# Mixture-of-experts tail of a post-norm decoder layer: residual scaling, the routed-expert loop, the final layer norm and the output store

A Trainium2 kernel in Tile, reviewed for correctness before it was run.

## The reference

~~~python
import numpy as np
import jax
import jax.numpy as jnp
def _softmax(x, axis=-1):
    return jax.nn.softmax(x, axis=axis)
def _gelu(x):
    return jax.nn.gelu(x, approximate=True)
def _silu(x):
    return jax.nn.silu(x)
def _sigmoid(x):
    return jax.nn.sigmoid(x)
def _layernorm(x, axis=-1, eps=1e-05):
    m = jnp.mean(x, axis=axis, keepdims=True)
    v = jnp.var(x, axis=axis, keepdims=True)
    return (x - m) / jnp.sqrt(v + eps)
def _scatter_add(tgt, idx, src, axis=0):
    return tgt.at[idx].add(src)
def _segment_sum(src, seg, n):
    return jax.ops.segment_sum(src, seg, n)
kernel_name = 'mk_decoder_postln_d1_seqx_r4_db32fb'
def setup_inputs(seed: int=0):
    np.random.seed(seed)
    _w = jnp.asarray
    def _rec_inputs():
        import jax
        import jax.numpy as jnp
        _rk = jax.random.key(seed)
        x = -9.806e-05 + 1 * jax.random.normal(jax.random.fold_in(_rk, 1), (8, 256, 256), jnp.float32)
        _lenS = 256 - jax.random.randint(jax.random.fold_in(_rk, 7), (8,), 0, max(1, 256 // 4) + 1, jnp.int32)
        _lenS2 = 120 - jax.random.randint(jax.random.fold_in(_rk, 8), (8,), 0, max(1, 120 // 4) + 1, jnp.int32)
        _ctx_1024P = jax.random.normal(jax.random.fold_in(_rk, 11), (8, 16, 256), jnp.float32)
        _ctx_1024c = jax.random.dirichlet(jax.random.fold_in(_rk, 511), 0.3 * jnp.ones((16,), jnp.float32), (8, 120))
        _ctx_1024t = jnp.einsum('bsk,bkd->bsd', _ctx_1024c, _ctx_1024P)
        _ctx_1024t = _ctx_1024t * jax.lax.rsqrt(jnp.mean(jnp.square(_ctx_1024t)) + 1e-12) * 0.953939
        ctx_1024 = -1.52775e-05 + 0.999936 * (_ctx_1024t + 0.3 * jax.random.normal(jax.random.fold_in(_rk, 611), (8, 120, 256), jnp.float32))
        return (x, ctx_1024)
    x, ctx_1024 = _rec_inputs()
    def _L0_attn_setup():
        import jax, jax.numpy as jnp
        import numpy as np
        DIM = 256
        HEADS = 16
        HEAD_DIM = 64
        key = jax.random.key(seed)
        ks = jax.random.split(key, 6)
        inner = HEADS * HEAD_DIM
        s = 0.02
        return {'x': jax.random.normal(ks[0], (2, 512, DIM), dtype=jnp.float32), 'Wq': jax.random.normal(ks[1], (DIM, inner), dtype=jnp.float32) * s, 'Wk': jax.random.normal(ks[2], (DIM, inner), dtype=jnp.float32) * s, 'Wv': jax.random.normal(ks[3], (DIM, inner), dtype=jnp.float32) * s, 'Wo': jax.random.normal(ks[4], (inner, DIM), dtype=jnp.float32) * s, 'bo': jax.random.normal(ks[5], (DIM,), dtype=jnp.float32) * s}
    _L0_attn_all = _L0_attn_setup()
    _L0_attn_in = {k: v for k, v in _L0_attn_all.items() if k in ('Wq', 'Wk', 'Wv', 'Wo', 'bo')}
    del _L0_attn_all
    def _L0_xattn_setup():
        import jax, jax.numpy as jnp
        import numpy as np
        D = 256
        NUM_ITERS = 3
        EPS = 1e-06
        SCALE = D ** (-0.5)
        def rmsnorm(x, w, eps=EPS):
            return x * jax.lax.rsqrt(jnp.mean(x * x, axis=-1, keepdims=True) + eps) * w
        def gru_cell(x, h, wih, whh, bih, bhh):
            gx = x @ wih.T + bih
            gh = h @ whh.T + bhh
            xr, xz, xn = jnp.split(gx, 3, axis=-1)
            hr, hz, hn = jnp.split(gh, 3, axis=-1)
            r = jax.nn.sigmoid(xr + hr)
            z = jax.nn.sigmoid(xz + hz)
            n = jnp.tanh(xn + r * hn)
            return (1.0 - z) * n + z * h
        key = jax.random.key(seed)
        ks = jax.random.split(key, 8)
        B, K, M, d = (8, 64, 1024, D)
        w_std = d ** (-0.5)
        return {'slots': jax.random.normal(ks[0], (B, K, d), jnp.float32), 'P': jax.random.normal(ks[1], (B, M, d), jnp.float32), 'Wq': jax.random.normal(ks[2], (d, d), jnp.float32) * w_std, 'Wk': jax.random.normal(ks[3], (d, d), jnp.float32) * w_std, 'Wv': jax.random.normal(ks[4], (d, d), jnp.float32) * w_std, 'gru_wih': jax.random.normal(ks[5], (3 * d, d), jnp.float32) * w_std, 'gru_whh': jax.random.normal(ks[6], (3 * d, d), jnp.float32) * w_std, 'gru_bih': jnp.zeros((3 * d,), jnp.float32), 'gru_bhh': jnp.zeros((3 * d,), jnp.float32), 'slot_norm_w': jnp.ones((d,), jnp.float32), 'input_norm_w': jnp.ones((d,), jnp.float32)}
    _L0_xattn_all = _L0_xattn_setup()
    _L0_xattn_in = {k: v for k, v in _L0_xattn_all.items() if k in ('Wq', 'Wk', 'Wv', 'gru_wih', 'gru_whh', 'gru_bih', 'gru_bhh', 'slot_norm_w', 'input_norm_w')}
    del _L0_xattn_all
    def _L0_ffn_setup():
        import jax, jax.numpy as jnp
        import numpy as np
        TOP_K = 2
        def _mlp(x, w1, b1, w2, b2):
            h = jax.nn.gelu(jnp.einsum('bsd,di->bsi', x, w1) + b1)
            return jnp.einsum('bsi,id->bsd', h, w2) + b2
        key = jax.random.key(seed)
        ks = jax.random.split(key, 8)
        B, S, D, I, E = (2, 512, 256, 1024, 8)
        s_in = 1.0 / np.sqrt(D)
        s_mid = 1.0 / np.sqrt(I)
        return {'x': jax.random.normal(ks[0], (B, S, D), jnp.float32), 'gate_w': jax.random.normal(ks[1], (D, E), jnp.float32) * s_in, 'gate_b': jnp.zeros((E,), jnp.float32), 'sh_w1': jax.random.normal(ks[2], (D, I), jnp.float32) * s_in, 'sh_b1': jnp.zeros((I,), jnp.float32), 'sh_w2': jax.random.normal(ks[3], (I, D), jnp.float32) * s_mid, 'sh_b2': jnp.zeros((D,), jnp.float32), 'ew1': jax.random.normal(ks[4], (E, D, I), jnp.float32) * s_in, 'eb1': jnp.zeros((E, I), jnp.float32), 'ew2': jax.random.normal(ks[5], (E, I, D), jnp.float32) * s_mid, 'eb2': jnp.zeros((E, D), jnp.float32)}
    _L0_ffn_all = _L0_ffn_setup()
    _L0_ffn_in = {k: v for k, v in _L0_ffn_all.items() if k in ('gate_w', 'gate_b', 'sh_w1', 'sh_b1', 'sh_w2', 'sh_b2', 'ew1', 'eb1', 'ew2', 'eb2')}
    del _L0_ffn_all
    return {'x': x, 'ctx_1024': ctx_1024, 'L0_attn_Wq': _L0_attn_in['Wq'], 'L0_attn_Wk': _L0_attn_in['Wk'], 'L0_attn_Wv': _L0_attn_in['Wv'], 'L0_attn_Wo': _L0_attn_in['Wo'], 'L0_attn_bo': _L0_attn_in['bo'], 'L0_xattn_Wq': _L0_xattn_in['Wq'], 'L0_xattn_Wk': _L0_xattn_in['Wk'], 'L0_xattn_Wv': _L0_xattn_in['Wv'], 'L0_xattn_gru_wih': _L0_xattn_in['gru_wih'], 'L0_xattn_gru_whh': _L0_xattn_in['gru_whh'], 'L0_xattn_gru_bih': _L0_xattn_in['gru_bih'], 'L0_xattn_gru_bhh': _L0_xattn_in['gru_bhh'], 'L0_xattn_slot_norm_w': _L0_xattn_in['slot_norm_w'], 'L0_xattn_input_norm_w': _L0_xattn_in['input_norm_w'], 'L0_ffn_gate_w': _L0_ffn_in['gate_w'], 'L0_ffn_gate_b': _L0_ffn_in['gate_b'], 'L0_ffn_sh_w1': _L0_ffn_in['sh_w1'], 'L0_ffn_sh_b1': _L0_ffn_in['sh_b1'], 'L0_ffn_sh_w2': _L0_ffn_in['sh_w2'], 'L0_ffn_sh_b2': _L0_ffn_in['sh_b2'], 'L0_ffn_ew1': _L0_ffn_in['ew1'], 'L0_ffn_eb1': _L0_ffn_in['eb1'], 'L0_ffn_ew2': _L0_ffn_in['ew2'], 'L0_ffn_eb2': _L0_ffn_in['eb2']}
def reference(x, ctx_1024, L0_attn_Wq, L0_attn_Wk, L0_attn_Wv, L0_attn_Wo, L0_attn_bo, L0_xattn_Wq, L0_xattn_Wk, L0_xattn_Wv, L0_xattn_gru_wih, L0_xattn_gru_whh, L0_xattn_gru_bih, L0_xattn_gru_bhh, L0_xattn_slot_norm_w, L0_xattn_input_norm_w, L0_ffn_gate_w, L0_ffn_gate_b, L0_ffn_sh_w1, L0_ffn_sh_b1, L0_ffn_sh_w2, L0_ffn_sh_b2, L0_ffn_ew1, L0_ffn_eb1, L0_ffn_ew2, L0_ffn_eb2):
    import jax
    import jax.numpy as jnp
    def _L0_attn_ref(x, Wq, Wk, Wv, Wo, bo):
        import jax, jax.numpy as jnp
        import numpy as np
        DIM = 256
        HEADS = 16
        HEAD_DIM = 64
        N, S, _ = x.shape
        scale = 1.0 / np.sqrt(HEAD_DIM).astype(np.float32)
        q = (x @ Wq).reshape(N, S, HEADS, HEAD_DIM).transpose(0, 2, 1, 3)
        k = (x @ Wk).reshape(N, S, HEADS, HEAD_DIM).transpose(0, 2, 1, 3)
        v = (x @ Wv).reshape(N, S, HEADS, HEAD_DIM).transpose(0, 2, 1, 3)
        logits = jnp.einsum('nhid,nhjd->nhij', q, k) * scale
        causal = 1000000000.0 * (jnp.tril(jnp.ones((S, S), dtype=logits.dtype)) - 1.0)
        logits = logits + causal[None, None, :, :]
        attn = jax.nn.softmax(logits, axis=-1)
        out = jnp.einsum('nhij,nhjd->nhid', attn, v)
        out = out.transpose(0, 2, 1, 3).reshape(N, S, HEADS * HEAD_DIM)
        return out @ Wo + bo
    def _L0_xattn_ref(slots, P, Wq, Wk, Wv, gru_wih, gru_whh, gru_bih, gru_bhh, slot_norm_w, input_norm_w):
        import jax, jax.numpy as jnp
        import numpy as np
        D = 256
        NUM_ITERS = 3
        EPS = 1e-06
        SCALE = D ** (-0.5)
        def rmsnorm(x, w, eps=EPS):
            return x * jax.lax.rsqrt(jnp.mean(x * x, axis=-1, keepdims=True) + eps) * w
        def gru_cell(x, h, wih, whh, bih, bhh):
            gx = x @ wih.T + bih
            gh = h @ whh.T + bhh
            xr, xz, xn = jnp.split(gx, 3, axis=-1)
            hr, hz, hn = jnp.split(gh, 3, axis=-1)
            r = jax.nn.sigmoid(xr + hr)
            z = jax.nn.sigmoid(xz + hz)
            n = jnp.tanh(xn + r * hn)
            return (1.0 - z) * n + z * h
        Pn = rmsnorm(P, input_norm_w)
        k_proj = Pn @ Wk.T
        v_proj = Pn @ Wv.T
        for _ in range(NUM_ITERS):
            sn = rmsnorm(slots, slot_norm_w)
            q_proj = sn @ Wq.T
            scores = jnp.einsum('bkd,bmd->bkm', q_proj, k_proj) * SCALE
            attn = jax.nn.softmax(scores, axis=-2)
            attn = attn / (jnp.sum(attn, axis=-1, keepdims=True) + EPS)
            updates = jnp.einsum('bkm,bmd->bkd', attn, v_proj)
            slots = gru_cell(updates, slots, gru_wih, gru_whh, gru_bih, gru_bhh)
        return slots
    def _L0_ffn_ref(x, gate_w, gate_b, sh_w1, sh_b1, sh_w2, sh_b2, ew1, eb1, ew2, eb2):
        import jax, jax.numpy as jnp
        import numpy as np
        TOP_K = 2
        def _mlp(x, w1, b1, w2, b2):
            h = jax.nn.gelu(jnp.einsum('bsd,di->bsi', x, w1) + b1)
            return jnp.einsum('bsi,id->bsd', h, w2) + b2
        E = ew1.shape[0]
        router_probs = jax.nn.softmax(jnp.einsum('bsd,de->bse', x, gate_w) + gate_b, axis=-1)
        expert_values, expert_indices = jax.lax.top_k(router_probs, k=TOP_K)
        expert_values = expert_values / (jnp.sum(expert_values, axis=-1, keepdims=True) + 1e-09)
        h = jax.nn.gelu(jnp.einsum('bsd,edi->bsei', x, ew1) + eb1)
        all_outputs = jnp.einsum('bsei,eid->bsed', h, ew2) + eb2
        one_hot = jax.nn.one_hot(expert_indices, E, dtype=x.dtype)
        weights_E = (one_hot * expert_values[..., None]).sum(axis=2)
        moe_out = jnp.einsum('bse,bsed->bsd', weights_E, all_outputs)
        return x + _mlp(x, sh_w1, sh_b1, sh_w2, sh_b2) + moe_out
    x = _layernorm(x + _L0_attn_ref(x, L0_attn_Wq, L0_attn_Wk, L0_attn_Wv, L0_attn_Wo, L0_attn_bo), axis=-1)
    x = _layernorm(x + _L0_xattn_ref(x, ctx_1024, L0_xattn_Wq, L0_xattn_Wk, L0_xattn_Wv, L0_xattn_gru_wih, L0_xattn_gru_whh, L0_xattn_gru_bih, L0_xattn_gru_bhh, L0_xattn_slot_norm_w, L0_xattn_input_norm_w), axis=-1)
    x = _layernorm(x + _L0_ffn_ref(x, L0_ffn_gate_w, L0_ffn_gate_b, L0_ffn_sh_w1, L0_ffn_sh_b1, L0_ffn_sh_w2, L0_ffn_sh_b2, L0_ffn_ew1, L0_ffn_eb1, L0_ffn_ew2, L0_ffn_eb2), axis=-1)
    return x
~~~

## The kernel before

This version gave wrong values:

~~~text
output 0 (8, 256, 256): relative error 4.202e-01 (under 2e-2 is asked for); farthest at (1, 201, 145): 2.3741159439086914 for 0.39934390783309937
~~~

~~~python
from contextlib import ExitStack
import concourse.bass as bass
import concourse.tile as tile
from concourse import mybir
from concourse.bass import ds, ts
from concourse.masks import make_identity
from concourse._compat import with_exitstack
F32 = mybir.dt.float32
AF = mybir.ActivationFunctionType
ALU = mybir.AluOpType
AX = mybir.AxisListType
B, S, D = 8, 256, 256
NT = B * S
MC = 120
H, HD = 16, 64
NE, FF = 8, 1024
P = 128
DC = D // P
BLK = 512
NBLK = NT // BLK
NSUB = BLK // P
BPB = BLK // S
NPAIR = H // 2
FC = FF // P
ITERS = 3
LN_EPS = 1e-5
RMS_EPS = 1e-6
ATT_EPS = 1e-6
TOPK_EPS = 1e-9
NEG = -1e9
@with_exitstack
def decoder_kernel(
    ctx: ExitStack,
    tc: tile.TileContext,
    x: bass.AP,
    cx: bass.AP,
    wq: bass.AP,
    wk: bass.AP,
    wv: bass.AP,
    wo: bass.AP,
    xwq: bass.AP,
    xwk: bass.AP,
    xwv: bass.AP,
    wihT: bass.AP,
    whhT: bass.AP,
    gate_w: bass.AP,
    sh_w1: bass.AP,
    sh_w2: bass.AP,
    ew1: bass.AP,
    ew2: bass.AP,
    vecs: bass.AP,
    rows: bass.AP,
    b2: bass.AP,
    out: bass.AP,
):
    nc = tc.nc
    const = ctx.enter_context(tc.tile_pool(name="const", bufs=1))
    act = ctx.enter_context(tc.tile_pool(name="act", bufs=1))
    stat = ctx.enter_context(tc.tile_pool(name="stat", bufs=4))
    wff = ctx.enter_context(tc.tile_pool(name="wff", bufs=2))
    ps_big = ctx.enter_context(tc.tile_pool(name="ps_big", bufs=2, space=bass.MemoryType.PSUM))
    ps_bk = ctx.enter_context(tc.tile_pool(name="ps_bk", bufs=4, space=bass.MemoryType.PSUM))
    def big(name):
        return ps_big.tile([P, 2, 512], F32, tag="big", name=name)
    def bank(name):
        return ps_bk.tile([P, 512], F32, tag="bk", name=name)
    flip = [0]
    def evac(dst, src):
        flip[0] ^= 1
        if flip[0]:
            nc.vector.tensor_copy(dst, src)
        else:
            nc.scalar.copy(dst, src)
    X = [act.tile([P, NSUB, D], F32, tag=f"X{i}", name=f"X{i}") for i in range(NBLK)]
    XT = [act.tile([P, DC, BLK], F32, tag=f"XT{i}", name=f"XT{i}") for i in range(NBLK)]
    def load_x(i):
        nc.sync.dma_start(X[i], x[ts(i, BLK), :].rearrange("(n p) d -> p n d", p=P))
    ident = const.tile([P, P], F32, name="ident")
    make_identity(nc, ident)
    ones = const.tile([P, P], F32, name="ones")
    nc.vector.memset(ones, 1.0)
    eps_ln = const.tile([P, 1], F32, name="eps_ln")
    nc.vector.memset(eps_ln, LN_EPS)
    eps_rms = const.tile([P, 1], F32, name="eps_rms")
    nc.vector.memset(eps_rms, RMS_EPS)
    mask = const.tile([P, 384], F32, name="mask")
    nc.vector.memset(mask, 0.0)
    for c0 in (0, 256):
        nc.gpsimd.affine_select(
            out=mask[:, c0 : c0 + P],
            in_=mask[:, c0 : c0 + P],
            compare_op=ALU.is_ge,
            fill=NEG,
            base=0,
            pattern=[[-1, P]],
            channel_multiplier=1,
        )
    rank = const.tile([P, NE], F32, name="rank")
    nc.gpsimd.iota(
        rank, pattern=[[-1, NE]], base=NE, channel_multiplier=0, allow_small_or_imprecise_dtypes=True
    )
    load_x(0)
    vec_sb = const.tile([P, vecs.shape[1]], F32, name="vec_sb")
    row_sb = const.tile([1, rows.shape[1]], F32, name="row_sb")
    b2_sb = const.tile([NE + 1, D], F32, name="b2_sb")
    gate_sb = const.tile([P, DC, NE], F32, name="gate_sb")
    b1c = vec_sb[:, 0 : (NE + 1) * FC].rearrange("p (e c) -> p e c", c=FC)
    v0 = (NE + 1) * FC
    bih = vec_sb[:, v0 : v0 + 6]
    bhh = vec_sb[:, v0 + 6 : v0 + 12]
    w_slot = vec_sb[:, v0 + 12 : v0 + 14]
    w_inp = vec_sb[:, v0 + 14 : v0 + 16]
    bo_row = row_sb[:, 0:D]
    gb_row = row_sb[:, D : D + NE]
    xwq_sb = const.tile([P, DC, D], F32, name="xwq_sb")
    xwk_sb = const.tile([P, DC, D], F32, name="xwk_sb")
    xwv_sb = const.tile([P, DC, D], F32, name="xwv_sb")
    wih_sb = const.tile([P, DC, 3 * D], F32, name="wih_sb")
    whh_sb = const.tile([P, DC, 3 * D], F32, name="whh_sb")
    def load_stage2():
        for t, w in ((xwk_sb, xwk), (xwq_sb, xwq), (xwv_sb, xwv), (wih_sb, wihT), (whh_sb, whhT), (gate_sb, gate_w)):
            nc.sync.dma_start(t, w.rearrange("(c p) o -> p c o", p=P))
        nc.sync.dma_start(b2_sb, b2)
    def load_expert(e):
        w1, w2 = (sh_w1, sh_w2) if e == NE else (ew1[e], ew2[e])
        w1_sb = wff.tile([P, DC, FF], F32, tag="w1", name=f"w1_{e}")
        w2_sb = wff.tile([P, FC, D], F32, tag="w2", name=f"w2_{e}")
        nc.sync.dma_start(w1_sb, w1.rearrange("(c p) f -> p c f", p=P))
        nc.sync.dma_start(w2_sb, w2.rearrange("(c p) d -> p c d", p=P))
        return w1_sb, w2_sb
    def to_feature_major(i):
        for dc in range(DC):
            pt = bank(f"xt_{i}_{dc}")
            for n in range(NSUB):
                nc.tensor.transpose(pt[:, ts(n, P)], X[i][:, n, ts(dc, P)], ident)
            evac(XT[i][:, dc, :], pt)
    def layernorm(i):
        mv = stat.tile([P, NSUB, 2], F32, tag="mv", name="mv")
        for n in range(NSUB):
            st = stat.tile([P, 6], F32, tag="bnst", name="bnst")
            nc.vector.bn_stats(st, X[i][:, n, :])
            nc.vector.bn_aggr(mv[:, n, :], st)
        rstd = stat.tile([P, NSUB], F32, tag="rstd", name="rstd")
        nc.scalar.activation(rstd, mv[:, :, 1], AF.Sqrt, bias=eps_ln)
        nc.vector.reciprocal(rstd, rstd)
        for n in range(NSUB):
            nc.vector.tensor_scalar(
                X[i][:, n, :], X[i][:, n, :], mv[:, n, 0:1], rstd[:, n : n + 1], ALU.subtract, ALU.mult
            )
    with (
        tc.tile_pool(name="a1", bufs=1) as a1,
        tc.tile_pool(name="a2", bufs=2) as a2,
        tc.tile_pool(name="a4", bufs=4) as a4,
    ):
        wq_sb = a1.tile([P, DC, H * HD], F32, name="wq_sb")
        wk_sb = a1.tile([P, DC, H * HD], F32, name="wk_sb")
        wv_sb = a1.tile([P, DC, H * HD], F32, name="wv_sb")
        wo_sb = a1.tile([P, NPAIR, D], F32, name="wo_sb")
        for t, w in ((wv_sb, wv), (wq_sb, wq), (wk_sb, wk), (wo_sb, wo)):
            nc.sync.dma_start(t, w.rearrange("(c p) o -> p c o", p=P))
        nc.sync.dma_start(row_sb, rows)
        for i in range(1, NBLK):
            load_x(i)
        nc.sync.dma_start(vec_sb, vecs)
        load_stage2()
        for i in range(NBLK):
            to_feature_major(i)
            V = []
            for bi in range(BPB):
                v = a2.tile([P, 2, H * HD], F32, tag="v", name=f"v_{i}_{bi}", bufs=3)
                for j in range(2):
                    pv = big(f"pv_{i}_{bi}_{j}")
                    for hf in range(2):
                        for dc in range(DC):
                            nc.tensor.matmul(
                                pv[:, hf, :],
                                XT[i][:, dc, ts(2 * bi + j, P)],
                                wv_sb[:, dc, ts(hf, 512)],
                                start=dc == 0,
                                stop=dc == DC - 1,
                            )
                    evac(v[:, j, :], pv.rearrange("p a b -> p (a b)"))
                V.append(v)
            OT = [a2.tile([P, NPAIR, S], F32, tag="ot", name=f"ot_{i}_{bi}") for bi in range(BPB)]
            for qd in range(H // 4):
                qT = a2.tile([P, 2, BLK], F32, tag="qT", name=f"qT_{i}_{qd}")
                kT = a2.tile([P, 2, BLK], F32, tag="kT", name=f"kT_{i}_{qd}")
                for t, w in ((qT, wq_sb), (kT, wk_sb)):
                    pq = big(f"pq_{i}_{qd}")
                    for pr in range(2):
                        for dc in range(DC):
                            nc.tensor.matmul(
                                pq[:, pr, :],
                                w[:, dc, ts(2 * qd + pr, P)],
                                XT[i][:, dc, :],
                                start=dc == 0,
                                stop=dc == DC - 1,
                            )
                    if t is qT:
                        nc.scalar.mul(t, pq, HD**-0.5)
                    else:
                        nc.vector.tensor_copy(t, pq)
                for bi in range(BPB):
                    t0 = bi * S
                    sc = a2.tile([P, 4, 384], F32, tag="sc", name=f"sc_{i}_{qd}_{bi}", bufs=3)
                    for pr in range(2):
                        pp = big(f"pp_{i}_{qd}_{bi}_{pr}")
                        for hh in range(2):
                            r = slice(hh * HD, (hh + 1) * HD)
                            nc.tensor.matmul(
                                pp[:, hh, 0:P],
                                qT[r, pr, ds(t0, P)],
                                kT[r, pr, ds(t0, P)],
                                start=True,
                                stop=True,
                            )
                            nc.tensor.matmul(
                                pp[:, hh, P:384],
                                qT[r, pr, ds(t0 + P, P)],
                                kT[r, pr, ds(t0, S)],
                                start=True,
                                stop=True,
                            )
                        nc.vector.tensor_tensor(
                            sc[:, ts(pr, 2), :],
                            pp[:, :, 0:384],
                            mask.unsqueeze(1).to_broadcast([P, 2, 384]),
                            ALU.add,
                        )
                    seg = (slice(0, P), slice(P, 384))
                    nmax = stat.tile([P, 2, 4], F32, tag="nmax", name="nmax")
                    sums = stat.tile([P, 2, 4], F32, tag="sums", name="sums")
                    for t in range(2):
                        nc.vector.tensor_reduce(nmax[:, t, :], sc[:, :, seg[t]], AX.X, ALU.max, negate=True)
                    for h in range(4):
                        for t in range(2):
                            nc.scalar.activation(
                                sc[:, h, seg[t]],
                                sc[:, h, seg[t]],
                                AF.Exp,
                                bias=nmax[:, t, h : h + 1],
                                accum_out=sums[:, t, h : h + 1],
                            )
                    nc.vector.reciprocal(sums, sums)
                    for t in range(2):
                        w = seg[t].stop - seg[t].start
                        nc.gpsimd.tensor_tensor(
                            sc[:, :, seg[t]],
                            sc[:, :, seg[t]],
                            sums[:, t, :].unsqueeze(2).to_broadcast([P, 4, w]),
                            ALU.mult,
                        )
                    po = bank(f"po_{i}_{qd}_{bi}").rearrange("p (a b) -> p a b", b=S)
                    for h in range(4):
                        pt = bank(f"pt_{i}_{qd}_{bi}_{h}")
                        for c in range(3):
                            nc.tensor.transpose(pt[:, ts(c, P)], sc[:, h, ts(c, P)], ident)
                        pT = a4.tile([P, 384], F32, tag="pT", name="pT")
                        evac(pT, pt[:, 0:384])
                        r = slice((h % 2) * HD, (h % 2 + 1) * HD)
                        hc = ts(4 * qd + h, HD)
                        nc.tensor.matmul(
                            po[r, h // 2, 0:S], V[bi][:, 0, hc], pT[:, 0:S], start=True, stop=False
                        )
                        nc.tensor.matmul(
                            po[r, h // 2, P:S], V[bi][:, 1, hc], pT[:, S:384], start=False, stop=True
                        )
                    evac(OT[bi][:, ts(qd, 2), :], po)
            for n2 in range(NSUB // 2):
                py = bank(f"py_{i}_{n2}").rearrange("p (a b) -> p a b", b=D)
                for a in range(2):
                    for pr in range(NPAIR):
                        nc.tensor.matmul(
                            py[:, a, :], OT[n2][:, pr, ts(a, P)], wo_sb[:, pr, :], start=pr == 0, stop=False
                        )
                    nc.tensor.matmul(py[:, a, :], ones[0:1, :], bo_row, start=False, stop=True)
                nc.vector.tensor_tensor(X[i][:, ts(n2, 2), :], py, X[i][:, ts(n2, 2), :], ALU.add)
            layernorm(i)
            to_feature_major(i)
    experts = {NE: load_expert(NE), 0: load_expert(0)}
    with tc.tile_pool(name="b1", bufs=1) as b1, tc.tile_pool(name="b2", bufs=2) as b2p:
        M = b1.tile([P, DC, B, MC], F32, name="M")
        G = b1.tile([MC, B, 3 * D], F32, name="G")
        brz = b1.tile([P, 4], F32, name="brz")
        nc.vector.tensor_tensor(brz, bih[:, 0:4], bhh[:, 0:4], ALU.add)
        with tc.tile_pool(name="bp", bufs=1) as bp:
            c_sb = bp.tile([MC, B, D], F32, name="c_sb")
            nc.sync.dma_start(c_sb, cx.rearrange("b m d -> m b d"))
            csq = bp.tile([MC, B, D], F32, name="csq")
            nc.gpsimd.tensor_tensor(csq, c_sb, c_sb, ALU.mult)
            cr = bp.tile([MC, B], F32, name="cr")
            nc.vector.tensor_reduce(cr, csq, AX.X, ALU.add)
            nc.scalar.activation(cr, cr, AF.Sqrt, bias=eps_rms[:MC], scale=1.0 / D)
            nc.vector.reciprocal(cr, cr)
            nc.gpsimd.tensor_tensor(c_sb, c_sb, cr.unsqueeze(2).to_broadcast([MC, B, D]), ALU.mult)
            pnT = bp.tile([P, DC, B, MC], F32, name="pnT")
            for dc in range(DC):
                for hf in range(2):
                    pt = bank(f"pn_{dc}_{hf}")
                    for k in range(4):
                        nc.tensor.transpose(
                            pt[:, ds(k * MC, MC)], c_sb[:, 4 * hf + k, ts(dc, P)], ident[:MC, :MC]
                        )
                    nc.vector.tensor_scalar(
                        pnT[:, dc, ts(hf, 4), :].rearrange("p b m -> p (b m)"),
                        pt[:, 0 : 4 * MC],
                        w_inp[:, dc : dc + 1],
                        None,
                        ALU.mult,
                    )
            AT = bp.tile([P, DC, D], F32, name="AT")
            C = bp.tile([P, DC, 3 * D], F32, name="C")
            for d in range(DC):
                pa = bank(f"pa_{d}")
                for o in range(DC):
                    nc.tensor.matmul(
                        pa[:, 0:D], xwk_sb[:, o, ts(d, P)], xwq_sb[:, o, :], start=o == 0, stop=o == DC - 1
                    )
                evac(AT[:, d, :], pa[:, 0:D])
                pc = big(f"pc_{d}")
                for hf in range(2):
                    for o in range(DC):
                        nc.tensor.matmul(
                            pc[:, hf, 0:384],
                            xwv_sb[:, o, ts(d, P)],
                            wih_sb[:, o, ts(hf, 384)],
                            start=o == 0,
                            stop=o == DC - 1,
                        )
                evac(C[:, d, :].rearrange("p (a b) -> p a b", a=2), pc[:, :, 0:384])
            for d in range(DC):
                for hf in range(2):
                    pm = bank(f"pm_{d}_{hf}")
                    for o in range(DC):
                        nc.tensor.matmul(
                            pm[:, 0 : 4 * MC],
                            AT[:, o, ts(d, P)],
                            pnT[:, o, ts(hf, 4), :].rearrange("p b m -> p (b m)"),
                            start=o == 0,
                            stop=o == DC - 1,
                        )
                    nc.vector.tensor_scalar(
                        M[:, d, ts(hf, 4), :].rearrange("p b m -> p (b m)"),
                        pm[:, 0 : 4 * MC],
                        w_slot[:, d : d + 1],
                        D**-0.5,
                        ALU.mult,
                        ALU.mult,
                    )
            for b in range(B):
                pg = big(f"pg_{b}")
                for hf in range(2):
                    for o in range(DC):
                        nc.tensor.matmul(
                            pg[:MC, hf, 0:384],
                            pnT[:, o, b, :],
                            C[:, o, ts(hf, 384)],
                            start=o == 0,
                            stop=o == DC - 1,
                        )
                evac(G[:, b, :].rearrange("p (a c) -> p a c", a=2), pg[:MC, :, 0:384])
        def attend(it, i):
            sq = b2p.tile([P, DC, BLK], F32, tag="sq", name=f"sq_{it}_{i}")
            nc.gpsimd.tensor_tensor(sq, XT[i], XT[i], ALU.mult)
            pr = bank(f"pr_{it}_{i}")
            for dc in range(DC):
                nc.tensor.matmul(pr[:MC, :], ones[:, :MC], sq[:, dc, :], start=dc == 0, stop=dc == DC - 1)
            rr = b2p.tile([MC, BLK], F32, tag="rr", name=f"rr_{it}_{i}")
            nc.scalar.activation(rr, pr[:MC, :], AF.Sqrt, bias=eps_rms[:MC], scale=1.0 / D)
            nc.vector.reciprocal(rr, rr)
            pz = bank(f"pz_{it}_{i}")
            for bi in range(BPB):
                for dc in range(DC):
                    nc.tensor.matmul(
                        pz[:MC, ts(bi, S)],
                        M[:, dc, BPB * i + bi, :],
                        XT[i][:, dc, ts(bi, S)],
                        start=dc == 0,
                        stop=dc == DC - 1,
                    )
            at = b2p.tile([MC, BPB, S], F32, tag="at", name=f"at_{it}_{i}", bufs=4)
            atf = at.rearrange("p a b -> p (a b)")
            nc.vector.tensor_tensor(atf, pz[:MC, :], rr, ALU.mult)
            nm = stat.tile([MC, BPB], F32, tag="nm", name="nm")
            sm = stat.tile([MC, BPB], F32, tag="sm", name="sm")
            nc.vector.tensor_reduce(nm, at, AX.X, ALU.max, negate=True)
            for bi in range(BPB):
                nc.scalar.activation(
                    at[:, bi, :], at[:, bi, :], AF.Exp, bias=nm[:, bi : bi + 1], accum_out=sm[:, bi : bi + 1]
                )
            nc.vector.reciprocal(sm, sm)
            nc.gpsimd.tensor_tensor(at, at, sm.unsqueeze(2).to_broadcast([MC, BPB, S]), ALU.mult)
            pd = bank(f"pd_{it}_{i}")
            nc.tensor.matmul(pd[:MC, :], ones[:MC, :MC], atf, start=True, stop=True)
            den = b2p.tile([MC, BLK], F32, tag="rr", name=f"den_{it}_{i}")
            nc.vector.tensor_scalar(den, pd[:MC, :], ATT_EPS, None, ALU.add)
            nc.vector.reciprocal(den, den)
            nc.vector.tensor_tensor(atf, atf, den, ALU.mult)
            return at
        def gru(it, i, at):
            sT = XT[i]
            def gate(g, hidden, given):
                pg = big(f"gate_{it}_{i}_{g}")
                for oc in range(DC):
                    o = ts(DC * g + oc, P)
                    if hidden:
                        for dc in range(DC):
                            nc.tensor.matmul(
                                pg[:, oc, :],
                                whh_sb[:, dc, o],
                                sT[:, dc, :],
                                start=dc == 0,
                                stop=not given and dc == DC - 1,
                            )
                    if given:
                        for bi in range(BPB):
                            nc.tensor.matmul(
                                pg[:, oc, ts(bi, S)],
                                G[:, BPB * i + bi, o],
                                at[:, bi, :],
                                start=not hidden,
                                stop=not hidden or bi == BPB - 1,
                            )
                return pg
            def tmp(tag):
                return b2p.tile([P, DC, BLK], F32, tag=tag, name=f"{tag}_{it}_{i}")
            r, z, n = tmp("r"), tmp("z"), tmp("n")
            p_r = gate(0, True, True)
            for oc in range(DC):
                nc.scalar.activation(r[:, oc, :], p_r[:, oc, :], AF.Sigmoid, bias=brz[:, oc : oc + 1])
            p_h = gate(2, True, False)
            for oc in range(DC):
                nc.vector.scalar_tensor_tensor(
                    n[:, oc, :], p_h[:, oc, :], bhh[:, 4 + oc : 5 + oc], r[:, oc, :], ALU.add, ALU.mult
                )
            p_x = gate(2, False, True)
            nc.vector.tensor_tensor(n, p_x, n, ALU.add)
            p_z = gate(1, True, True)
            for oc in range(DC):
                nc.scalar.activation(z[:, oc, :], p_z[:, oc, :], AF.Sigmoid, bias=brz[:, 2 + oc : 3 + oc])
            for oc in range(DC):
                nc.scalar.activation(n[:, oc, :], n[:, oc, :], AF.Tanh, bias=bih[:, 4 + oc : 5 + oc])
            nc.gpsimd.tensor_tensor(r, sT, n, ALU.subtract)
            nc.gpsimd.tensor_tensor(r, r, z, ALU.mult)
            nc.vector.tensor_tensor(sT, r, n, ALU.add)
        for it in range(ITERS):
            ats = [attend(it, i) for i in range(NBLK)]
            for i in range(NBLK):
                gru(it, i, ats[i])
        for i in range(NBLK):
            for n2 in range(NSUB // 2):
                pt = bank(f"st_{i}_{n2}").rearrange("p (a b) -> p a b", b=D)
                for a in range(2):
                    for dc in range(DC):
                        nc.tensor.transpose(
                            pt[:, a, ts(dc, P)], XT[i][:, dc, ts(2 * n2 + a, P)], ident
                        )
                nc.vector.tensor_tensor(X[i][:, ts(n2, 2), :], pt, X[i][:, ts(n2, 2), :], ALU.add)
            layernorm(i)
            to_feature_major(i)
    with tc.tile_pool(name="f1", bufs=1) as f1, tc.tile_pool(name="f2", bufs=2) as f2:
        W = []
        WT = []
        def route(i):
            shape = [P, NSUB, NE]
            def t(name):
                return f2.tile(shape, F32, tag=name, name=f"{name}_{i}")
            def s(name):
                return f2.tile([P, NSUB], F32, tag=name, name=f"{name}_{i}")
            def wide(a):
                return a.unsqueeze(2).to_broadcast(shape)
            def tt(o, a, b, op):
                nc.vector.tensor_tensor(o, a, b, op)
            pl = bank(f"pl_{i}")[:, 0 : NSUB * NE].rearrange("p (n e) -> p n e", e=NE)
            for n in range(NSUB):
                for dc in range(DC):
                    nc.tensor.matmul(
                        pl[:, n, :], XT[i][:, dc, ts(n, P)], gate_sb[:, dc, :], start=dc == 0, stop=False
                    )
                nc.tensor.matmul(pl[:, n, :], ones[0:1, :], gb_row, start=False, stop=True)
            pb, mx, sm = t("pb"), s("mx"), s("sm")
            nc.vector.tensor_reduce(mx, pl, AX.X, ALU.max)
            tt(pb, pl, wide(mx), ALU.subtract)
            nc.scalar.activation(pb, pb, AF.Exp)
            nc.vector.tensor_reduce(sm, pb, AX.X, ALU.add)
            nc.vector.reciprocal(sm, sm)
            tt(pb, pb, wide(sm), ALU.mult)
            rankb = rank.unsqueeze(1).to_broadcast(shape)
            def best(src, k):
                top, first, hot = s(f"top{k}"), s(f"first{k}"), t(f"hot{k}")
                nc.vector.tensor_reduce(top, src, AX.X, ALU.max)
                tt(hot, src, wide(top), ALU.is_equal)
                tt(hot, hot, rankb, ALU.mult)
                nc.vector.tensor_reduce(first, hot, AX.X, ALU.max)
                tt(hot, hot, wide(first), ALU.is_equal)
                return top, hot
            top1, hot1 = best(pb, 1)
            rest = t("rest")
            nc.vector.scalar_tensor_tensor(rest, hot1, -2.0, pb, ALU.mult, ALU.add)
            top2, hot2 = best(rest, 2)
            den = s("den")
            tt(den, top1, top2, ALU.add)
            nc.vector.tensor_scalar(den, den, TOPK_EPS, None, ALU.add)
            nc.vector.reciprocal(den, den)
            tt(hot1, hot1, hot2, ALU.add)
            tt(hot1, hot1, pb, ALU.mult)
            w = f1.tile([P, NSUB, NE + 1], F32, tag=f"w{i}", name=f"w{i}")
            nc.vector.memset(w, 1.0)
            tt(w[:, :, 0:NE], hot1, wide(den), ALU.mult)
            pw = bank(f"pw_{i}")
            for n in range(NSUB):
                nc.tensor.matmul(pw[: NE + 1, ts(n, P)], w[:, n, :], ident, start=True, stop=True)
            wT = f1.tile([NE + 1, BLK], F32, tag=f"wT{i}", name=f"wT{i}")
            nc.vector.tensor_copy(wT, pw[: NE + 1, :])
            W.append(w)
            WT.append(wT)
        def up(e, i):
            w1_sb = experts[e][0]
            hT = f2.tile([P, FC, BLK], F32, tag="hT", name=f"hT_{e}_{i}")
            for c2 in range(FC // 2):
                ph = big(f"ph_{e}_{i}_{c2}")
                for a in range(2):
                    c = 2 * c2 + a
                    for dc in range(DC):
                        nc.tensor.matmul(
                            ph[:, a, :],
                            w1_sb[:, dc, ts(c, P)],
                            XT[i][:, dc, :],
                            start=dc == 0,
                            stop=dc == DC - 1,
                        )
                    nc.scalar.activation(
                        hT[:, c, :], ph[:, a, :], AF.Gelu_apprx_tanh, bias=b1c[:, e, c : c + 1]
                    )
            return hT
        def down(e, i, hT):
            w2_sb = experts[e][1]
            for n2 in range(NSUB // 2):
                po = bank(f"pf_{e}_{i}_{n2}").rearrange("p (a b) -> p a b", b=D)
                for a in range(2):
                    n = 2 * n2 + a
                    for c in range(FC):
                        nc.tensor.matmul(
                            po[:, a, :],
                            hT[:, c, ts(n, P)],
                            w2_sb[:, c, :],
                            start=c == 0,
                            stop=e != NE and c == FC - 1,
                        )
                    if e == NE:
                        nc.tensor.matmul(po[:, a, :], WT[i][:, ts(n, P)], b2_sb, start=False, stop=True)
                if e == NE:
                    nc.vector.tensor_tensor(X[i][:, ts(n2, 2), :], po, X[i][:, ts(n2, 2), :], ALU.add)
                else:
                    for a in range(2):
                        n = 2 * n2 + a
                        nc.vector.scalar_tensor_tensor(
                            X[i][:, n, :], po[:, a, :], W[i][:, n, e : e + 1], X[i][:, n, :], ALU.mult, ALU.add
                        )
            if e == NE:
                pass
                nc.sync.dma_start(out[ts(i, BLK), :].rearrange("(n p) d -> p n d", p=P), X[i])
        for i in range(NBLK):
            route(i)
        order = [NE]
        pending = None
        for k, e in enumerate(order):
            if e not in experts:
                experts[e] = load_expert(e)
            for i in range(NBLK):
                hT = up(e, i)
                if pending is not None:
                    down(*pending)
                pending = (e, i, hT)
        down(*pending)
def kernel(**inputs):
    import numpy as _np
    import concourse.bacc as _bacc
    import concourse.tile as _tile
    from concourse import mybir as _mybir
    from concourse.bass_utils import run_bass_kernel_spmd as _run
    a = {k: _np.asarray(v) for k, v in inputs.items()}
    def columns(v):
        return v.reshape(-1, P).T
    b1 = _np.concatenate([a["L0_ffn_eb1"].reshape(-1), a["L0_ffn_sh_b1"]])
    vecs = _np.concatenate(
        [
            columns(v)
            for v in (
                b1,
                a["L0_xattn_gru_bih"],
                a["L0_xattn_gru_bhh"],
                a["L0_xattn_slot_norm_w"],
                a["L0_xattn_input_norm_w"],
            )
        ],
        axis=1,
    )
    rows = _np.concatenate([a["L0_attn_bo"], a["L0_ffn_gate_b"]])[None, :]
    b2 = _np.concatenate([a["L0_ffn_eb2"], a["L0_ffn_sh_b2"][None, :]], axis=0)
    args_np = [
        ("x", a["x"].reshape(NT, D)),
        ("ctx", a["ctx_1024"]),
        ("wq", a["L0_attn_Wq"]),
        ("wk", a["L0_attn_Wk"]),
        ("wv", a["L0_attn_Wv"]),
        ("wo", a["L0_attn_Wo"]),
        ("xwq", a["L0_xattn_Wq"]),
        ("xwk", a["L0_xattn_Wk"]),
        ("xwv", a["L0_xattn_Wv"]),
        ("wihT", a["L0_xattn_gru_wih"].T),
        ("whhT", a["L0_xattn_gru_whh"].T),
        ("gate_w", a["L0_ffn_gate_w"]),
        ("sh_w1", a["L0_ffn_sh_w1"]),
        ("sh_w2", a["L0_ffn_sh_w2"]),
        ("ew1", a["L0_ffn_ew1"]),
        ("ew2", a["L0_ffn_ew2"]),
        ("vecs", vecs),
        ("rows", rows),
        ("b2", b2),
    ]
    nc = _bacc.Bacc("TRN2", target_bir_lowering=False, num_devices=1)
    arrays, args = {}, []
    for name, v in args_np:
        v = _np.ascontiguousarray(v)
        arrays[f"in_{name}_dram"] = v
        args.append(
            nc.dram_tensor(f"in_{name}_dram", v.shape, _mybir.dt.from_np(v.dtype), kind="ExternalInput").ap()
        )
    args.append(nc.dram_tensor("out_0_dram", (NT, D), F32, kind="ExternalOutput").ap())
    with _tile.TileContext(nc) as tc:
        decoder_kernel(tc, *args)
    r = _run(nc, [arrays], core_ids=[0])
    return r.results[0]["out_0_dram"].reshape(B, S, D)
~~~

## The change

The change completes the feed-forward stage. The shared expert runs first and folds in both residual copies of the input, because the feed-forward block itself returns `x + ...` and the outer layer adds `x` again. The eight routed experts then run in turn, with weights double-buffered and each expert's second matmul delayed by one block behind the next block's first matmul. After the last expert, each 512-token block is layer-normalised in place and stored.

~~~diff
--- before.py
+++ after.py
@@ -549,21 +549,24 @@
                         )
                     if e == NE:
                         nc.tensor.matmul(po[:, a, :], WT[i][:, ts(n, P)], b2_sb, start=False, stop=True)
                 if e == NE:
-                    nc.vector.tensor_tensor(X[i][:, ts(n2, 2), :], po, X[i][:, ts(n2, 2), :], ALU.add)
+                    xs = X[i][:, ts(n2, 2), :].rearrange("p a b -> p (a b)")
+                    nc.vector.scalar_tensor_tensor(
+                        xs, xs, 2.0, po.rearrange("p a b -> p (a b)"), ALU.mult, ALU.add
+                    )
                 else:
                     for a in range(2):
                         n = 2 * n2 + a
                         nc.vector.scalar_tensor_tensor(
                             X[i][:, n, :], po[:, a, :], W[i][:, n, e : e + 1], X[i][:, n, :], ALU.mult, ALU.add
                         )
-            if e == NE:
-                pass
+            if e == NE - 1:
+                layernorm(i)
                 nc.sync.dma_start(out[ts(i, BLK), :].rearrange("(n p) d -> p n d", p=P), X[i])
         for i in range(NBLK):
             route(i)
-        order = [NE]
+        order = [NE, *range(NE)]
         pending = None
         for k, e in enumerate(order):
             if e not in experts:
                 experts[e] = load_expert(e)
~~~

## The check

The check is the build for the chip, then a run in the instruction-level simulator with its race detector on. The run must end, and the outputs must be finite and agree with the reference within bounds. The ways it can end:

A. it passes
B. a data race: two accesses to the same memory (SBUF, PSUM or DRAM) that nothing orders, a PSUM bank conflict among them
C. a semaphore race: a wait that different increments can meet, or an increment or clear that is not ordered with a wait and can change what the wait sees
D. deadlock or hang: instructions wait on each other for ever, whether the build finds the cycle, the simulator stops, or the run times out
E. NaN or inf turns up in an output or on the way
F. wrong values: finite, but they differ from the reference by more than the check allows
G. a read of memory that was never written or still holds another tile's data, or an access out of bounds
H. the build refuses the kernel: no space, an operand or instruction that the hardware rules do not allow, or a check of the builder such as low-precision accumulation
I. the chip stops the program with an error

## The review, before the run

**Residual algebra.** The reference ends in LN(x + (x + mlp + moe)), so X must be counted twice. At `e == NE` the code runs `scalar_tensor_tensor(xs, xs, 2.0, po..., ALU.mult, ALU.add)`, which gives 2·X + po. `NE` comes first in `order`, so the doubling acts on the clean stage-2 X. Each later expert adds po·W. The layer norm and store sit under `e == NE - 1`, the last entry of `[NE, *range(NE)]`, so each block is normalised and stored once.

**What the earlier wrong run says.** That version emitted x + mlp. With unit-variance x, mlp variance about 0.425 and moe variance about 0.23, the reference divides by √4.65 ≈ 2.16. The difference is 0.073x + 0.537·mlp − 0.463·moe, with RMS about 0.42. The report says 0.4202. The missing tail explains that error, so attention, slot attention and GRU are very probably right. The figure cannot rule out a hidden error of a few percent.

**Routing (least trusted).** All `eb2` and `sh_b2` are zero, so `W` did not affect the earlier output; it does now.
- `rank` is 8..1, so `hot * rankb` followed by max and `is_equal` gives a one-hot at the lowest tied index, as top_k does.
- `rest = -2*hot1 + pb` leaves the other probabilities exact and makes the winner negative, so `hot2` is the true second.
- The weights are (hot1+hot2)·pb/(top1+top2+1e-9), as in the reference.
- `w` is set to 1.0 before columns 0:8 are written, so column 8 stays 1.
- A flip between close second and third choices on one token of 2048 costs about 0.01 of relative error at most.

**Weight slots.** `wff` has bufs=2 for `w1` and `w2`. `NE` and 0 fill them. `load_expert(1)` is traced after `up(0,3)`, by which point `down(NE,3)` has been emitted, since it ran after `up(0,0)`. Each later load likewise takes the slot of the expert two places back, whose last `down` is already in the program. No cycle arises, and Tile orders the DMA after the PE reads.

**hT.** bufs=2. `up` for step t needs the slot of step t−2, whose `down` was emitted during step t−1.

**PSUM.** Two `big` tiles of two banks plus four `bk` tiles make 8 banks. In `down`, groups a=0 and a=1 share a bank but run one after the other. As the Trainium skill's "PSUM — Partial Sum Buffer" page states, a starting matmul clears written-bits, not data, so the finished a=0 half survives. For routed experts `stop=e != NE and c == FC - 1` closes the group. For `NE` the bias matmul closes it.

**Operands.** `xs` is a contiguous [128, 512] view and `po` is one bank. Each new vector instruction has one PSUM tensor input. The immediate form already runs in `rest`, and the PSUM/pointer/SBUF form already runs in `gru`. All is fp32.

**X[i] ordering.** Every update is an in-place Vector write tracked by Tile, and the output DMA reads X[i] after `layernorm(i)`. XT[i] is not rewritten in this stage, so every expert sees the same input.

**Layer norm.** It is the same function used twice before. The `stat` pool is still open, with bufs=4. The variance is clearly positive, so there is no NaN source.

**Indices.** `b1c[:, e, c]` maps to column 8e+c, matching the concatenation of `eb1` then `sh_b1`. `W[i][:, n, e : e + 1]` has token on partition, as `po` does. `ew1[e]` and `ew2[e]` use the load path already run for expert 0.

**Space.** No new tile tags appear, so SBUF and PSUM footprints are unchanged from a version that built.

**Sync queue.** The 14 extra weight loads and the final stores wait only on work already issued.

A 0.94, B 0.01, C 0.005, D 0.01, E 0.005, F 0.02, G 0.003, H 0.005, I 0.002.

Forecast: A.

## The result

The version passed the check.

## Why

**The residual is counted twice, once per block.** The reference normalises x + (x + mlp + moe). `order = [NE, *range(NE)]` puts the shared expert first, and for each block `down(NE, i)` is traced before `down(0, i)`. So `xs, xs, 2.0, po.rearrange("p a b -> p (a b)"), ALU.mult, ALU.add` doubles the stage-two X alone. Each routed expert's later write to X[i] adds `po * W` in place, and Tile orders these writes through the tile. With the routed experts first and the norm moved after the shared expert, the 2.0 would have doubled their sum too (not run).

**Normalise and store happen once, last.** `if e == NE - 1:` selects expert 7, the last in `order`. It sits outside the `n2` loop, so both halves of X[i] are complete before `layernorm(i)`, and the store follows. The closing `down(*pending)` covers the last block. One indent deeper, `layernorm(i)` would have normalised the second half before expert 7's term was added to it (not run).

**Weight slots.** The nine experts share two slots per tag. Shared expert 8 and expert 0 hold them first. `load_expert(1)` is traced after `up(0, 3)`. The last reader of the shared weights, `down(8, 3)`, was traced earlier, right after `up(0, 0)`. The same spacing holds for experts 2 to 7, so each load waits only on work ahead of it in the code. The run before never reused these slots; the passing run did, fourteen times over the two tags. The `hT` rotation was not new: four blocks through two slots already ran.

**The shared PSUM bank in `down`.** Group a=0 finishes all its matmuls before a=1 starts. The Trainium skill, "PSUM — Partial Sum Buffer", says that a starting matmul clears the bank's written-bits and leaves the data, so the finished half survives. With the `c` loop outside the `a` loop, a=1's start would have cleared a=0's bits and lost its first partial product (not run). `stop=e != NE and c == FC - 1` closes routed groups, and the bias matmul closes the shared one.

**Routing weights.** In the earlier run W reached the output only through `b2_sb`, which is all zero. Its values were therefore untested, though a NaN there would have turned up. Now `W[i][:, n, e : e + 1]` scales each expert, and the result agrees within bounds.

**What the two runs decide.** The earlier version stored x + mlp, unnormalised. Taking mlp variance 0.425 and moe variance 0.23, the gap to the reference is about 0.073x + 0.537·mlp − 0.463·moe, or 0.42 in RMS. The run printed 4.202e-01. That match, followed by the pass, places the earlier fault in the missing tail.

**Not settled.** The passing error is not printed, so the margin under 2e-2 is unknown. No run separates the parts of the change: the factor 2.0, the routed experts and the final norm were added together. Whether any token's second and third choices nearly tie was not measured.

## On a chip

A simulator pass leaves open whether the chip's `Exp`, `Sqrt`, `Sigmoid` and `Tanh` results, and the products upstream of the gate, keep every close routing choice the same. The Trainium skill, "ScalarE: Activation LUTs", reports errors of up to 165 ULP for exp and 58 for sqrt on the chip, measured for inputs in [1, 2). Nothing shown gives a chip run or timing of this kernel.

## The review in hindsight

The forecast was right. The deciding step was to turn the earlier error into a prediction: "The difference is 0.073x + 0.537·mlp − 0.463·moe, with RMS about 0.42." It made an unfinished tail far likelier than a faulty upstream stage, though, as the review said, it could not rule out an error of a few percent, and it left mainly the added lines, the slot reuse and the routing weights to examine. The review also saw that zero `eb2` and `sh_b2` had kept W out of the earlier output, and rightly ranked routing as least proven.

One weakness is real: the variances 0.425 and 0.23 are stated without derivation, though the argument leans on them. They can be rebuilt. The first is the mean square of gelu on unit-variance input, passed through `w2` scaled by 1/√1024. The second is that figure times the sum of the two squared routing weights, about 0.54. The review also left one inference unused: the finite earlier output already showed that `w` held no NaN, since NaN times zero is NaN.

## What to carry to other kernels

When an unfinished version reports an error, estimate from the reference what the missing terms alone would produce; a match makes a large numerical fault unlikely in the code already there whose values affect the output, but an error of a few percent, enough to fail a 2e-2 bound, can hide under it. When a loop is lengthened, recheck what depends on first and last trips: one-time scaling, group closing, final normalisation and store. Count slot reuse afresh as well, because a short loop may never have reused a slot. A value multiplied by zero inputs has been tested for NaN but not for correctness.
